# A change to a kernel

A Trainium2 kernel in Tile. Each change is traced through the code before it is run; then its result is given, and at the end why.

## The reference

~~~python
import numpy as np
import jax
import jax.numpy as jnp
def _softmax(x, axis=-1):
    return jax.nn.softmax(x, axis=axis)
def _gelu(x):
    return jax.nn.gelu(x, approximate=True)
def _silu(x):
    return jax.nn.silu(x)
def _sigmoid(x):
    return jax.nn.sigmoid(x)
def _layernorm(x, axis=-1, eps=1e-05):
    m = jnp.mean(x, axis=axis, keepdims=True)
    v = jnp.var(x, axis=axis, keepdims=True)
    return (x - m) / jnp.sqrt(v + eps)
def _scatter_add(tgt, idx, src, axis=0):
    return tgt.at[idx].add(src)
def _segment_sum(src, seg, n):
    return jax.ops.segment_sum(src, seg, n)
kernel_name = 'mk_cond_seq_d1_seqx_r2_8b4419'
def setup_inputs(seed: int=0):
    np.random.seed(seed)
    _w = jnp.asarray
    def _rec_inputs():
        import jax
        import jax.numpy as jnp
        _rk = jax.random.key(seed)
        x = -0.0003929 + 0.9999 * jax.random.normal(jax.random.fold_in(_rk, 1), (4, 1024, 512), jnp.float32)
        _lenS = 1024 - jax.random.randint(jax.random.fold_in(_rk, 7), (4,), 0, max(1, 1024 // 4) + 1, jnp.int32)
        _lenS2 = 1024 - jax.random.randint(jax.random.fold_in(_rk, 8), (4,), 0, max(1, 1024 // 4) + 1, jnp.int32)
        cond_256 = -0.0209273 + 1.04763 * jax.random.normal(jax.random.fold_in(_rk, 11), (4, 128), jnp.float32)
        return (x, cond_256)
    x, cond_256 = _rec_inputs()
    def _L0_cond_setup():
        import jax, jax.numpy as jnp
        import numpy as np
        EPS = 1e-06
        def act_quant(x):
            scale = 127.0 / jnp.clip(jnp.max(jnp.abs(x), axis=-1, keepdims=True), 1e-05, None)
            return jnp.clip(jnp.round(x * scale), -128.0, 127.0) / scale
        def weight_quant(w):
            scale = 1.0 / jnp.clip(jnp.mean(jnp.abs(w)), 1e-05, None)
            return jnp.clip(jnp.round(w * scale), -1.0, 1.0) / scale
        key = jax.random.key(seed)
        k0, k1, k2, k3, k4 = jax.random.split(key, 5)
        B, S, D, FF, C = (4, 2048, 512, 2048, 128)
        return {'x': jax.random.normal(k0, (B, S, D), jnp.float32), 'cond': jax.random.normal(k1, (B, C), jnp.float32), 'norm_w': jax.random.normal(k2, (D, C), jnp.float32) * 0.02, 'up_w': jax.random.normal(k3, (2 * FF, D), jnp.float32) * 0.02, 'down_w': jax.random.normal(k4, (D, FF), jnp.float32) * 0.02}
    _L0_cond_all = _L0_cond_setup()
    _L0_cond_in = {k: v for k, v in _L0_cond_all.items() if k in ('norm_w', 'up_w', 'down_w')}
    del _L0_cond_all
    return {'x': x, 'cond_256': cond_256, 'L0_cond_norm_w': _L0_cond_in['norm_w'], 'L0_cond_up_w': _L0_cond_in['up_w'], 'L0_cond_down_w': _L0_cond_in['down_w']}
def reference(x, cond_256, L0_cond_norm_w, L0_cond_up_w, L0_cond_down_w):
    import jax
    import jax.numpy as jnp
    def _L0_cond_ref(x, cond, norm_w, up_w, down_w):
        import jax, jax.numpy as jnp
        import numpy as np
        EPS = 1e-06
        def act_quant(x):
            scale = 127.0 / jnp.clip(jnp.max(jnp.abs(x), axis=-1, keepdims=True), 1e-05, None)
            return jnp.clip(jnp.round(x * scale), -128.0, 127.0) / scale
        def weight_quant(w):
            scale = 1.0 / jnp.clip(jnp.mean(jnp.abs(w)), 1e-05, None)
            return jnp.clip(jnp.round(w * scale), -1.0, 1.0) / scale
        scale = cond @ norm_w.T + 1.0
        ms = jnp.mean(x * x, axis=-1, keepdims=True)
        h = x * (scale[:, None, :] * jax.lax.rsqrt(ms + EPS))
        u = h @ up_w.T
        val, gate = jnp.split(u, 2, axis=-1)
        h = val * jax.nn.gelu(gate, approximate=False)
        hq = h + jax.lax.stop_gradient(act_quant(h) - h)
        wq = down_w + jax.lax.stop_gradient(weight_quant(down_w) - down_w)
        y = hq @ wq.T
        return y + x
    x = _L0_cond_ref(x, cond_256, L0_cond_norm_w, L0_cond_up_w, L0_cond_down_w)
    return x
_drawn_inputs = setup_inputs
def setup_inputs(seed=0):
    import zlib
    import numpy as np
    out = dict(_drawn_inputs(seed))
    spreads = {}
    factors = {}
    for name, (base, spread) in spreads.items():
        noise = np.random.default_rng([zlib.crc32(name.encode()), seed]).standard_normal(out[name].shape)
        drawn = base * np.exp(spread * noise) if base else spread * noise
        out[name] = jnp.asarray(drawn.astype(out[name].dtype))
    for name, factor in factors.items():
        out[name] = (out[name] * factor).astype(out[name].dtype)
    return out
~~~

## The kernel

This version passes the check below. Parts that the changes do not touch are left out, as marked.

~~~python
from contextlib import ExitStack
import concourse.bass as bass
import concourse.tile as tile
from concourse import bass_isa, mybir
from concourse.masks import make_identity
from concourse._compat import with_exitstack
F32 = mybir.dt.float32
F16 = mybir.dt.float16
BF16 = mybir.dt.bfloat16
F8 = mybir.dt.float8e4
I32 = mybir.dt.int32
AF = mybir.ActivationFunctionType
ALU = mybir.AluOpType
AX = mybir.AxisListType
PSUM = bass.MemoryType.PSUM
P = 128
EXPONENT = 0x7F800000
MAGIC = 1.5 * 2.0**23
EPS = 1e-6
W_UP = 2.0**12
X_UP = 2.0**8
C_ALL = 7
SX = {4: 0, 5: 1, 6: 2, 0: 3, 1: 4}
SY = {3: 0, 2: 1}
W_AT = {
# ... lines 26 to 38 left out
):
    nc = tc.nc
    PE, ACT, DVE, POOL, SP = nc.tensor, nc.scalar, nc.vector, nc.gpsimd, nc.sync
    B, S, D = x.shape
    C = cond.shape[1]
    FF = down_w.shape[1]
    TOK = 512
    HALF = D // 2
    NA = TOK // P
    NK = D // P
    NJ = FF // P
# ... lines 50 to 52 left out
    cpool = ctx.enter_context(tc.tile_pool(name="const", bufs=1))
    sm = ctx.enter_context(tc.tile_pool(name="small", bufs=2))
    wpool = ctx.enter_context(tc.tile_pool(name="work", bufs=2))
    psum = ctx.enter_context(tc.tile_pool(name="psum", bufs=2, space=PSUM))
    ident = cpool.tile([P, P], F32, name="ident")
    neghalf = cpool.tile([P, 4], F32, name="neghalf")
    DVE.memset(neghalf, -0.5)
    one = cpool.tile([P, 1], F32, name="one")
    DVE.memset(one, 1.0)
    ones = one.to_broadcast([P, P])
    R = cpool.tile([P, 2, NA * 2048], F32, name="R")
    M_AT = NA * C_ALL * HALF
    NSLOT = NJ + 2
    H = cpool.tile([P, NSLOT, 2, TOK], F32, name="H")
    wd = cpool.tile([P, 2, 4, NJ // 2, P], BF16, name="wd")
    wd8 = wd.bitcast(F8).rearrange("p c k j (o y) -> p c k j o y", y=2)
    SXY = cpool.tile([P, 2, 7, 2, HALF], F16, name="SXY")
# ... lines 70 to 83 left out
    def t_view(b):
        v = R[:, b % 2].bitcast(F16)[:, : NA * C_ALL * 2 * HALF]
        return v.rearrange("p (a c l k t) -> p a c l k t", a=NA, c=C_ALL, l=2, k=2)
    def q_view(b):
        v = R[:, b % 2].bitcast(BF16)
        return v.rearrange("p (a h j t) -> p a h j t", a=NA, h=2, j=NJ)
    def m_view(b, h):
        return R[:, b % 2, M_AT + TOK * h : M_AT + TOK * (h + 1)]
    XP = R[:, 0, 0:4096].bitcast(F16)
    XP = XP.rearrange("p (l k t) -> p l k t", l=2, k=NK)
# ... lines 94 to 97 left out
    def s_tile(g):
        if g >= NJ:
            return SXY[:, (g + 1) % 2]
        return S_more if g % 3 == 2 else SXY[:, g % 3]
    def h_slots(g, n=1):
        s = g % NSLOT
        return H[:, s : s + n]
    def pow2_floor(t):
        ti = t.bitcast(I32)
        DVE.tensor_scalar(ti, ti, EXPONENT, None, ALU.bitwise_and)
    def bank(tag, bufs, shape=None, name=None):
        return psum.tile(shape or [P, TOK], F32, name=name or tag, tag=tag, bufs=bufs)
    def po_bank(name, shape=None):
        return bank("po", 3, shape, name)
    scT = cpool.tile([P, NK, B], F32, name="scT")
    dx = cpool.tile([P, B], F32, name="dx")
    ux = cpool.tile([P, B], F32, name="ux")
# ... lines 115 to 119 left out
    def cond_load_rest():
        v = cond[1:].rearrange("b c -> (b c)").partition_broadcast(P)
        ACT.dma_start(out=cb[:, 1:].rearrange("p b c -> p (b c)"), in_=v)
    def cond_first_row():
        pc = bank("B", 1, name="pc")
        PE.matmul(pc[:, :C], ones[:1, :], cn, start=True, stop=True)
        return pc
    def cond_scale(b, rows):
        for k in range(NK):
            DVE.scalar_tensor_tensor(
                dots, nw[:, k], 1.0, rows[:, :C], ALU.mult, ALU.mult, accum_out=scT[:, k, b : b + 1]
            )
    def cond_scale_rest():
        n = B - 1
        v = H[:, 9:11].rearrange("p s h t -> p (s h t)")[:, : n * NK * C]
        v = v.rearrange("p (b k c) -> p b k c", b=n, k=NK)
        s = cb[:, 1:].rearrange("p b (o c) -> p b o c", o=1).to_broadcast([P, n, NK, C])
        w = nw.rearrange("p (o k) c -> p o k c", o=1).to_broadcast([P, n, NK, C])
        DVE.tensor_tensor(v, w, s, ALU.mult)
        DVE.tensor_reduce(scT[:, :, 1:].rearrange("p k b -> p b k"), v, AX.X, ALU.add)
    def cond_largest(b0, b1):
        v = scT[:, :, b0:b1]
        DVE.tensor_scalar(v, v, 1.0, None, ALU.add)
        mx = sm.tile([P, B], F32, name=f"mx_{b0}", tag="mx")[:, : b1 - b0]
        DVE.tensor_reduce(
            mx, v.rearrange("p k b -> p b k"), AX.X, ALU.max, apply_absolute_value=True
        )
        return mx
    def cond_over(mx, b0, b1, tag):
        pm = bank(tag, {"po": 3}.get(tag, 2), [B, P], f"pm_{b0}")[: b1 - b0]
        PE.transpose(pm, mx, ident)
        return pm
    def cond_range(pm, b0, b1):
        n = b1 - b0
        d4 = sm.tile([B, 1], F32, name=f"d4_{b0}", tag="d4")[:n]
        DVE.tensor_reduce(d4, pm, AX.X, ALU.max)
        DVE.tensor_scalar(d4, d4, 1e-30, None, ALU.max)
        pow2_floor(d4)
        dg = sm.tile([B, B], F32, name=f"dg_{b0}", tag="dg")[:n, :n]
        DVE.tensor_scalar(dg, ident[:n, :n], d4, 1.0 / X_UP, ALU.mult, ALU.mult)
        return dg
    def cond_spread(dg, b0, b1, tag):
        n = b1 - b0
        pd = bank(tag, {"po": 3}.get(tag, 2), [P, B], f"pd_{b0}")[:, :n]
        PE.matmul(pd, ones[:n, :], dg, start=True, stop=True)
        return pd
    def cond_undo(pd, b0, b1):
        DVE.reciprocal(ux[:, b0:b1], pd)
        if b0 == 0:
            DVE.tensor_scalar(scT[:, :, 0], scT[:, :, 0], ux[:, 0:1], None, ALU.mult)
        DVE.tensor_copy(dx[:, b0:b1], pd)
    def cond_rows():
        for b in range(1, B):
            SP.dma_start(out=rows_dram[b].rearrange("(k p) -> p k", p=P), in_=scT[:, :, b])
    def cond_load_scale(b):
        sc = wpool.tile([P, D], F32, name=f"sc_{b}", tag="sc", bufs=1)
        SP.dma_start(out=sc, in_=rows_dram[b].partition_broadcast(P))
        return sc
    def cond_bring(b, sc):
        DVE.tensor_scalar(sc, sc, ux[:, b : b + 1], None, ALU.mult)
    sw = cpool.tile([P, NJ, 2], F32, name="sw")
    sg0 = sm.tile([P, NJ, 2], F32, name="sg_0", tag="sg")
    up_v = up_w.rearrange("(t j p) d -> j p t d", t=2, p=P)
    W_SLOT = {1: 12, 2: 13, 0: 14}
    iv = {}
    pw = {}
    def wn(j):
        return H[:, W_SLOT[j % 3]]
    def wf(j):
        return H[:, 11 if j == 2 else 15 + j % 2].rearrange("p t (n f) -> p (t n) f", n=2)
    sf = H[:, 17].rearrange("p t (n f) -> p (t n) f", n=2)
    def w_load(j, ts=(1, 0)):
        for t in ts:
            SP.dma_start(out=wn(j)[:, t], in_=up_v[j][:, t])
    def w_largest(j, t0=0, t1=2):
        t = slice(t0, t1)
        am = sm.tile([P, 2], F32, name=f"wam_{j}_{t0}", tag="wam")[:, t]
        DVE.tensor_reduce(am, wn(j)[:, t], AX.X, ALU.max, apply_absolute_value=True)
        return am
    def w_factor(j, am, t0=0, t1=2):
        t = slice(t0, t1)
        pow2_floor(am)
        DVE.tensor_scalar(sw[:, j, t], am, 2.0**-100, 1.0 / W_UP, ALU.max, ALU.mult)
        if j not in iv:
            iv[j] = sm.tile([P, 2], F32, name=f"iv_{j}", tag="iv", bufs=3)
        DVE.reciprocal(iv[j][:, t], sw[:, j, t])
    def w_range(j, t0=0, t1=2):
        w_factor(j, w_largest(j, t0, t1), t0, t1)
    def w_gain(j):
        DVE.tensor_scalar(sg0[:, j, :], sw[:, j, :], dx[:, 0:1], None, ALU.mult)
    ROWS = 5
    def w_scale(j, ts=(1, 0), eng=None):
        eng = eng or (ACT if j >= ROWS else POOL)
        for t in ts:
            w, r = wn(j)[:, t], iv[j][:, t : t + 1]
            if eng is ACT:
                ACT.activation(w, w, AF.Copy, scale=r)
            else:
                eng.tensor_scalar(w, w, r, 1.0, ALU.mult, ALU.mult)
    def w_turn(j, banks=None, ts=(1, 0)):
        if j not in pw:
            pw[j] = banks or [po_bank(f"pw_{j}_{t}") for t in (1, 0)]
        for t in ts:
            n = 1 - t
            for k in range(NK):
                PE.transpose(
                    pw[j][n][:, k * P : (k + 1) * P], wn(j)[:, t, k * P : (k + 1) * P], ident
                )
    def a_parts(j):
        s = s_tile(j)
        return s[:, 3:5], s[:, 6] if j >= ROWS else A21[:, j % 3], s[:, 5]
    def w_row_parts(j):
        v = H[:, 15 + j % 2].bitcast(F16).rearrange("p t d -> p (t d)")
        v = v.rearrange("p (n w f) -> p n w f", n=4, w=2)
        f = wn(j).rearrange("p t (n f) -> p t n f", n=2)
        return (v[:, 0:2], f[:, 1]), (v[:, 2:3], f[:, 0, 1:2]), (v[:, 3:4], f[:, 0, 0:1])
    def w_rows(j):
        for o, f in w_row_parts(j):
            ACT.copy(o[:, :, 0], f)
        for o, f in w_row_parts(j):
            DVE.tensor_tensor(o[:, :, 1], f, o[:, :, 0], ALU.subtract)
        SP.dma_start_transpose(
            s_tile(j)[:, 3:7].rearrange("p n w (k f) -> p (n w k) f", k=2),
            H[:, 15 + j % 2].bitcast(F16).rearrange("p t d -> p (t d)"),
        )
    def w_high(j, ts=(1, 0)):
        gate, a21, a22 = a_parts(j)
        g, v = (p.rearrange("p (n f) -> p n f", n=2) for p in pw[j])
        if 1 in ts:
            ACT.copy(gate[:, :, 0], g)
        if 0 in ts:
            ACT.copy(a21[:, 0], v[:, 0])
            ACT.copy(a22[:, 0], v[:, 1])
    def w_low(j, ts=(1, 0)):
        gate, a21, a22 = a_parts(j)
        g, v = (p.rearrange("p (n f) -> p n f", n=2) for p in pw[j])
        if 1 in ts:
            DVE.tensor_tensor(gate[:, :, 1], g, gate[:, :, 0], ALU.subtract)
        if 0 in ts:
            DVE.tensor_tensor(a21[:, 1], v[:, 0], a21[:, 0], ALU.subtract)
            DVE.tensor_tensor(a22[:, 1], v[:, 1], a22[:, 0], ALU.subtract)
    def w_evac(j):
        for n in range(2):
            ACT.copy(wf(j)[:, 2 * n : 2 * n + 2].rearrange("p n f -> p (n f)"), pw[j][n])
    def s_sums(j):
        if j >= ROWS:
            v = wn(j).rearrange("p t (n f) -> p t n f", n=2)
            a11, a12, a21, a22 = v[:, 1, 0], v[:, 1, 1], v[:, 0, 0], v[:, 0, 1]
        else:
            a11, a12, a21, a22 = (wf(j)[:, n] for n in range(4))
        POOL.tensor_tensor(sf[:, 0], a21, a22, ALU.add)
        POOL.tensor_tensor(sf[:, 2], a11, a21, ALU.subtract)
        POOL.tensor_tensor(sf[:, 1], sf[:, 0], a11, ALU.subtract)
        POOL.tensor_tensor(sf[:, 3], a12, sf[:, 1], ALU.subtract)
    def s_parts(j):
        s = s_tile(j)
        s4 = A21[:, j % 3 : j % 3 + 1] if j >= ROWS else s[:, 6:7]
        return (s[:, 0:3], sf[:, 0:3]), (s4, sf[:, 3:4])
    def s_high(j):
        for s, f in s_parts(j):
            ACT.copy(s[:, :, 0], f)
    def s_low(j, eng):
        for s, f in s_parts(j):
            eng.tensor_tensor(s[:, :, 1], f, s[:, :, 0], ALU.subtract)
    def s_spill(j):
        if j < ROWS:
            SP.dma_start(out=s_dram[j], in_=s_tile(j).rearrange("p c w f -> p (c w f)"))
            return
        SP.dma_start(
            out=s_dram[j, :, :Y_AT], in_=s_tile(j)[:, 0:6].rearrange("p c w f -> p (c w f)")
        )
        SP.dma_start(
            out=s_dram[j, :, Y_AT:], in_=A21[:, j % 3].rearrange("p w f -> p (w f)")
        )
    Y_AT = 6 * 2 * HALF
    def s_load(g, c0, c1, turn=False):
        s, d = s_tile(g)[:, c0:c1], s_dram[g % NJ, :, c0 * 2 * HALF : c1 * 2 * HALF]
        if turn:
            SP.dma_start_transpose(s.rearrange("p c w (k f) -> p (c w k) f", k=2), d)
        else:
            SP.dma_start(out=s.rearrange("p c w f -> p (c w f)"), in_=d)
    def s_load_x(g):
        if g % NJ < ROWS:
            s_load(g, 0, 5)
        else:
            s_load(g, 3, 5)
            s_load(g, 0, 3, True)
    def s_load_y(g):
        if g % NJ < ROWS:
            s_load(g, 5, 7)
        else:
            s_load(g, 5, 6)
            s_load(g, 6, 7, True)
    wmean = cpool.tile([P, 1], F32, name="wmean")
    wsc = cpool.tile([P, 1], F32, name="wsc")
    wsum = cpool.tile([P, 2 * NK], F32, name="wsum")
    HF = FF // 2
    ND = 2 * NK
    def d_part(n):
        return R[:, 1, n * HF : (n + 1) * HF]
    def d_at(n):
        return n // 4 + 2 * (n % 2), n // 2 % 2, n % 2
    def d_load(n):
        c, u, _ = d_at(n)
        SP.dma_start(out=d_part(n), in_=down_w[c * P : (c + 1) * P, u * HF : (u + 1) * HF])
    def d_sum(n):
        jk = wpool.tile([P, HF], BF16, name=f"djk_{n}", tag="gm", bufs=1)
        ACT.activation(jk, d_part(n), AF.Abs, accum_out=wsum[:, n : n + 1])
    def d_total():
        part = sm.tile([P, 1], F32, name="wpart", bufs=1)
        DVE.tensor_reduce(part, wsum, AX.X, ALU.add)
        return part
    def d_mean(part):
        pm = po_bank("pmean", [P, 1])
        PE.matmul(pm, ones, part, start=True, stop=True)
        DVE.tensor_scalar(wmean, pm, 1.0 / (D * FF), 1e-5, ALU.mult, ALU.max)
        DVE.reciprocal(wsc, wmean)
    def d_round(n):
        dn = d_part(n)
        DVE.tensor_scalar(dn, dn, wsc, 1.0, ALU.mult, ALU.min)
        DVE.tensor_scalar(dn, dn, -1.0, MAGIC, ALU.max, ALU.add)
    tn = []
    def d_put(n):
        _, u, y = d_at(n)
        if y == 0:
            tn.append(wpool.tile([P, HF], BF16, name=f"tn_{n}", tag="v"))
        t8 = tn[-1].bitcast(F8).rearrange("p (f y) -> p f y", y=2)
        ACT.activation(t8[:, :, y], d_part(n), AF.Copy, bias=-MAGIC, saturate=False)
        if y:
            SP.dma_start_transpose(wd[:, n // 4, u], tn[-1])
    def w_block(name):
        k, y = W_AT[name]
        return wd8[:, :, k, :, :, y]
    D_SUMS = [("T1", "B12", "B11"), ("T2", "B22", "T1"), ("T3", "B22", "B12"), ("T4", "B21", "T2")]
    def d_sums(ns):
        for n, c in [(n, c) for n in ns for c in range(2)]:
            o, m, l = (w_block(name) for name in D_SUMS[n])
            DVE.tensor_tensor(o[:, c], m[:, c], l[:, c], ALU.subtract, saturate=False)
    def rsqrt(ssq, rs):
        DVE.tensor_scalar(ssq, ssq, 1.0 / D, EPS, ALU.mult, ALU.add)
        POOL.tensor_tensor(rs, ssq, neghalf[:, : rs.shape[-1]], ALU.pow)
    class Tokens:
        def __init__(self, b, a, at=None, nx_at=None):
            self.b, self.a = b, a
            if at is None:
                self.xn = wpool.tile([P, 2, D], F32, name=f"xn_{b}_{a}", tag="xn", bufs=1)
                self.xt = wpool.tile([P, 4, HALF], F32, name=f"xt_{b}_{a}", tag="xt", bufs=1)
            else:
                v = h_slots(at, 2)
                self.xn = v[:, 0]
                self.xt = v[:, 1].rearrange("p h (n d) -> p (h n) d", n=2)
            self.nx_at = nx_at
        def load(self):
            SP.dma_start(out=self.xn, in_=xv[self.b, self.a])
        def norm(self):
            b, a = self.b, self.a
            jk = self.xt.rearrange("p (h n) d -> p h (n d)", h=2)
            ssq = sm.tile([P, 2], F32, name=f"ssq_{b}_{a}", tag="ssq")
            self.rs = sm.tile([P, 2], F32, name=f"rs_{b}_{a}", tag="rs")
            for h in range(2):
                ACT.activation(
                    jk[:, h], self.xn[:, h], AF.Square, accum_out=ssq[:, h : h + 1]
                )
            rsqrt(ssq, self.rs)
        def scale(self, sc):
            xn, xt = self.xn, self.xt
            for h in range(2):
                if self.b == 1:
                    r = self.rs[:, h : h + 1]
                    DVE.scalar_tensor_tensor(xn[:, h], xn[:, h], r, sc, ALU.mult, ALU.mult)
                    continue
                ACT.activation(xn[:, h], xn[:, h], AF.Copy, scale=self.rs[:, h : h + 1])
                POOL.tensor_tensor(xn[:, h], xn[:, h], sc, ALU.mult)
            if self.b > 1:
                self.sums()
        def sums(self):
            xn, xt = self.xn, self.xt
            b11, b21 = xn[:, 0, :HALF], xn[:, 0, HALF:]
            b12, b22 = xn[:, 1, :HALF], xn[:, 1, HALF:]
            POOL.tensor_tensor(xt[:, 3], b22, b12, ALU.subtract)
            POOL.tensor_tensor(xt[:, 1], b12, b11, ALU.subtract)
            POOL.tensor_tensor(xt[:, 2], xt[:, 3], b11, ALU.add)
            POOL.tensor_tensor(xt[:, 0], b21, xt[:, 2], ALU.subtract)
        def parts(self):
            nx = self.nx
            return [
                (nx[:, 0:2], self.xn[:, 0].rearrange("p (c d) -> p c d", c=2)),
                (nx[:, 2:3], self.xn[:, 1:2, HALF:]),
                (nx[:, 3:7], self.xt),
            ]
        def high(self):
            if self.nx_at is None:
                self.nx = wpool.tile(
                    [P, C_ALL, 2, HALF], F16, name=f"nx_{self.b}_{self.a}", tag="nx", bufs=1
                )
            else:
                v = h_slots(self.nx_at, 2).bitcast(F16).rearrange("p s h t -> p (s h t)")
                self.nx = v[:, : C_ALL * 2 * HALF].rearrange(
                    "p (c l d) -> p c l d", c=C_ALL, l=2
                )
            for n, f in self.parts():
                ACT.copy(n[:, :, 0], f)
        def low(self, eng):
            for n, f in self.parts():
                eng.tensor_tensor(n[:, :, 1], f, n[:, :, 0], ALU.subtract)
        def turn(self):
            SP.dma_start_transpose(
                t_view(self.b)[:, self.a].rearrange("p c l k t -> p (c l k) t"),
                self.nx.rearrange("p c l d -> p (c l d)"),
            )
    TERMS = [(w, 1 - w, k) for w in (1, 0) for k in range(2)] + [(0, 0, k) for k in range(2)]
    def product(c, g, ps, start, stop):
        s = s_tile(g)[:, SX[c] if c in SX else 5 + SY[c]]
        s = s.rearrange("p w (k f) -> p w k f", k=2)
        tv = t_view(g // NJ)
        o = ps.rearrange("p (a t) -> p a t", t=P)
        for n, (w, l, k) in enumerate(TERMS):
            PE.matmul(
                o, s[:, w, k, :], tv[:, :, c, l, k, :],
                start=start and n == 0, stop=stop and n == len(TERMS) - 1,
                skip_group_check=True,
            )
    def plain(j, t, h, ps):
        gate, a21, a22 = a_parts(j)
        a = [gate[:, 0], gate[:, 1]] if t else [a21, a22]
        a = [v.rearrange("p w (k f) -> p w k f", k=2) for v in a]
        terms = [(w, 1 - w, k) for k in range(NK) for w in (1, 0)]
        high = [(0, 0, k) for k in range(NK)]
        terms = high + terms if j < 2 else terms + high
        for n, (w, l, k) in enumerate(terms):
            PE.matmul(
                ps, a[k // 2][:, w, k % 2, :], XP[:, l, k, h * TOK : (h + 1) * TOK],
                start=n == 0, stop=n == len(terms) - 1,
            )
    sg = {0: sg0}
    def gains(b):
        sg[b] = sm.tile([P, NJ, 2], F32, name=f"sg_{b}", tag="sg")
        DVE.tensor_scalar(sg[b], sw, dx[:, b : b + 1], None, ALU.mult)
    def gain(g, t):
        return sg[g // NJ][:, g % NJ, t : t + 1]
    def h_half(g, h):
        return h_slots(g)[:, 0, h]
    def nothing():
        pass
    def plain_half(j, h, between=nothing):
        pg = bank(*(("A", 2) if h or j == 1 else ("B", 1)), name=f"pg_{j}_{h}")
        plain(j, 1, h, pg)
        t1 = wpool.tile([P, TOK], F32, name=f"g_{j}_{h}", tag="t1")
        ACT.activation(t1, pg, AF.Gelu, scale=gain(j, 1))
        between()
        pv = bank("E", 2, name=f"pv_{j}_{h}")
        plain(j, 0, h, pv)
        DVE.scalar_tensor_tensor(h_half(j, h), pv, gain(j, 0), t1, ALU.mult, ALU.mult)
    def plain_first(between):
# ... lines 474 to 488 left out
        t1 = wpool.tile([P, TOK], F32, name="g_0_0", tag="t1")
# ... lines 490 to 494 left out
    ):
        up = g < B * NJ
        prev = live.pop(g - 1, None)
        def first_value():
            product(5, g, cur["A"], False, True)
            cur["t2"] = wpool.tile([P, TOK], F32, name=f"t2_{g}", tag="t2")
            ACT.copy(cur["t2"], cur["A"])
        early()
        if up:
# ... lines 504 to 510 left out
            cur["v"] = wpool.tile([P, TOK], F32, name=f"v_{g}", tag="v")
# ... lines 512 to 515 left out
            cur["t1"] = wpool.tile([P, TOK], F32, name=f"t1_{g}", tag="t1")
# ... lines 517 to 543 left out
    def pair_max(b, i, h):
        v = h_slots(b * NJ + 2 * i, 2)[:, :, h].rearrange("p j t -> p t j")
        m = m_view(b, h)
        if i == 0:
            return [lambda: DVE.tensor_reduce(m, v, AX.X, ALU.max, apply_absolute_value=True)]
        gm = []
        def largest():
            gm.append(wpool.tile([P, TOK], F32, name=f"gm_{b}_{i}_{h}", tag="gm", bufs=1))
            DVE.tensor_reduce(gm[0], v, AX.X, ALU.max, apply_absolute_value=True)
        return [largest, lambda: DVE.tensor_tensor(m, m, gm[0], ALU.max)]
    ready = sm.tile([P, 1], F32, name="ready", bufs=1)
    DVE.memset(ready, 0.0)
    def get_ready():
        POOL.partition_all_reduce(ready, ready, P, bass_isa.ReduceOp.max)
    def am_tile(b):
        return wpool.tile([P, 2 * TOK], F32, name=f"am_{b}", tag="am", bufs=1)
    def token_max(b, h, am):
        c = slice(h * TOK, (h + 1) * TOK)
        POOL.partition_all_reduce(am[:, c], m_view(b, h), P, bass_isa.ReduceOp.max)
    def token_scale(h, am):
        c = slice(h * TOK, (h + 1) * TOK)
        yield 0.5, lambda: DVE.tensor_scalar(
            am[:, c], am[:, c], 1e-5, 1.0 / 127.0, ALU.max, ALU.mult
        )
        def part(n):
            c = slice(n * P, (n + 1) * P)
            return lambda: DVE.reciprocal(am[:, c], am[:, c])
        for n in range(h * NA, (h + 1) * NA):
            yield 0.9, part(n)
    def token_turn(b, am, h0=0, h1=2):
        c = slice(h0 * TOK, h1 * TOK)
        SP.dma_start(out=am_dram[b : b + 1, c], in_=am[0:1, c])
    def token_undo(b, dq, h0=0, h1=2):
        n = slice(h0 * NA, h1 * NA)
        v = am_dram[b : b + 1, h0 * TOK : h1 * TOK].rearrange("o (n p) -> p (o n)", p=P)
        SP.dma_start(out=dq[:, n], in_=v)
        def bring():
            DVE.reciprocal(dq[:, n], dq[:, n])
            DVE.tensor_scalar(dq[:, n], dq[:, n], wmean, None, ALU.mult)
        return bring
    def grid_of(b, i, h):
        return h_slots(b * NJ + 2 * i, 2)[:, :, h], q_view(b)[:, :, h, 2 * i : 2 * i + 2]
    def by_tile(v):
        return v.rearrange("p j (a t) -> p a j t", a=NA)
    def quant_scale(b, i, h, s):
        v, _ = grid_of(b, i, h)
        r = s[:, h * TOK : (h + 1) * TOK].rearrange("p (o t) -> p o t", o=1)
        DVE.tensor_tensor(v, v, r.to_broadcast([P, 2, TOK]), ALU.mult)
    def quant_round(b, i, h):
        v, q = grid_of(b, i, h)
        DVE.tensor_scalar(q, by_tile(v), MAGIC, MAGIC, ALU.add, ALU.subtract)
    def quant_up(b, i, h):
        v, _ = grid_of(b, i, h)
        ACT.activation(v, v, AF.Copy, bias=MAGIC)
    def quant_down(b, i, h):
        v, q = grid_of(b, i, h)
        ACT.activation(q, by_tile(v), AF.Copy, bias=-MAGIC)
    def rows_of(b, h, a):
        r = b * S + h * TOK + a * P
        return slice(r, r + P)
    def down_load(b, h, a):
        xr = wpool.tile([P, D], F32, name=f"xr_{b}_{h}_{a}", tag="xr")
        SP.dma_start(out=xr, in_=xf[rows_of(b, h, a), :])
        return xr
    def down_mm(b, h, a, po, js, y0=0, y1=2):
        q = q_view(b)
        n = NJ // 2
        for j in js:
            PE.matmul(
                po.rearrange("p (y c o) -> p y c o", c=2, o=P),
                q[:, a, h, j],
                wd8[:, :, j // n, j % n, :, y0:y1].rearrange("p c o y -> p y c o"),
                start=j == 0, stop=j == NJ - 1,
            )
    def down_end(b, h, a, po, xr, dq, c=slice(None), eng=SP):
        n = h * NA + a
        DVE.scalar_tensor_tensor(xr, po, dq[:, n : n + 1], xr, ALU.mult, ALU.add)
        eng.dma_start(out=of[rows_of(b, h, a), c], in_=xr)
    class Pair:
        def __init__(self, b, a):
            self.b, self.a = b, a
            self.s = {}
        def part(self, h, u, dt=BF16):
            v = R[:, self.b % 2].bitcast(dt)
            v = v.rearrange("p (a h u n) -> p a h u n", a=NA, h=2, u=2)
            return v[:, self.a, h, u]
        def sum1(self, place):
            self.s[1] = place.bitcast(BF16)
            DVE.tensor_tensor(self.s[1], self.part(1, 0), self.part(1, 1), ALU.add)
        def sums(self, place2=None, place4=None):
            a11, a12, a21 = self.part(0, 0), self.part(0, 1), self.part(1, 0)
            self.s[2] = place2.bitcast(F16) if place2 is not None else self.part(0, 0, F16)
            self.s[4] = place4.bitcast(F16) if place4 is not None else self.part(0, 1, F16)
            DVE.tensor_tensor(a21, a11, a21, ALU.subtract)
            DVE.tensor_tensor(self.s[2], self.s[1], a11, ALU.subtract)
            DVE.tensor_tensor(self.s[4], a12, self.s[2], ALU.subtract)
            self.s[3] = a21
        def product(self, w, name, bank, half, start, stop, both=False):
            w = w.rearrange("p (j t) -> p j t", t=P)
            t = w_block(name)
            n = NJ // 2
            for j in range(n):
                m, po = t[:, :, j], bank[:, half * HALF : (half + 1) * HALF]
                po = po.rearrange("p (c o) -> p c o", c=2)
                if both and j == 0:
                    m = m.rearrange("p (y c) o -> p y c o", y=1).to_broadcast([P, 2, 2, P])
                    po = bank.rearrange("p (y c o) -> p y c o", y=2, c=2)
                PE.matmul(
                    po, w[:, j], m, start=start and j == 0, stop=stop and j == n - 1,
                    skip_group_check=True,
                )
        def first(self, banks):
            self.banks = k1, _, k3 = banks
            self.product(self.part(0, 0), "B11", k1, 1, True, True, True)
            ACT.copy(k1[:, :HALF], k1[:, HALF:])
            self.product(self.s[1], "T1", k3, 0, True, True)
            self.product(self.part(0, 1), "B21", k1, 0, False, True)
        def third(self, xrs, dq):
            k1, k2, k3 = self.banks
            self.xrs, self.dq = xrs, dq
            self.product(self.s[2], "T2", k1, 1, False, True)
            ACT.copy(k2[:, HALF:], k1[:, HALF:])
            for h in range(2):
                self.onto(h, k3[:, :HALF], slice(HALF, D))
        def fourth(self):
            k1, k2, _ = self.banks
            self.product(self.s[4], "B22", k1, 1, False, True)
            self.product(self.s[3], "T3", k2, 1, False, True)
            ACT.copy(k2[:, :HALF], k2[:, HALF:])
            self.onto(0, k1, slice(None))
        def fifth(self):
            k2 = self.banks[1]
            self.product(self.part(1, 1), "T4", k2, 0, False, True)
            self.onto(1, k2, slice(None))
            for h in range(2):
                SP.dma_start(out=of[rows_of(self.b, h, self.a), :], in_=self.xrs[h])
        def onto(self, h, v, c):
            n = h * NA + self.a
            xr = self.xrs[h][:, c]
            DVE.scalar_tensor_tensor(xr, v, self.dq[:, n : n + 1], xr, ALU.mult, ALU.add)
    ctx.enter_context(tc.manual_schedule())
    start_t = sm.tile([P, 1], F32, name="start_t", bufs=1)
    eps = sm.tile([P, 1], F32, name="eps", bufs=1)
    DVE.memset(eps, EPS)
    ACT.dma_start(out=cn, in_=cond[0:1])
    SP.dma_start(out=nw, in_=norm_w.rearrange("(k p) c -> p k c", p=P))
    ACT.activation(start_t, one, AF.Sqrt)
    X0 = H[:, 4:8].rearrange("p s h d -> p (s h) d")
    def first_load(n, m=1):
        SP.dma_start(
            out=X0[:, n : n + m],
            in_=xf[n * P : (n + m) * P, :].rearrange("(s p) d -> p s d", p=P),
        )
    ssq0 = sm.tile([P, 8], F32, name="ssq0", bufs=1)
    rs0 = sm.tile([P, 8], F32, name="rs0", bufs=1)
    def first_sum(n, eng=ACT):
        v, j, a = X0[:, n], junk[:, n % 4], ssq0[:, n : n + 1]
        if eng is ACT:
            ACT.activation(j, v, AF.Square, accum_out=a)
        else:
            eng.scalar_tensor_tensor(j, v, 1.0, v, ALU.mult, ALU.mult, accum_out=a)
    def rsqrt_start(t, y):
        z = sm.tile([P, NA], F32, name="newton", bufs=1)
        ACT.activation(z, t, AF.Sqrt, scale=1.0 / D, bias=eps)
        DVE.tensor_scalar(t, t, 1.0 / D, EPS, ALU.mult, ALU.add)
        DVE.reciprocal(y, z)
        DVE.tensor_tensor(z, y, y, ALU.mult)
        DVE.scalar_tensor_tensor(z, z, -0.5, t, ALU.mult, ALU.mult)
        DVE.scalar_tensor_tensor(y, z, 1.5, y, ALU.add, ALU.mult)
    def first_scale(n, eng):
        r = rs0[:, n : n + 1]
        if eng is ACT:
            ACT.activation(X0[:, n], X0[:, n], AF.Copy, scale=r)
        else:
            eng.tensor_scalar(X0[:, n], X0[:, n], r, 1.0, ALU.mult, ALU.mult)
    def first_turn(n, pts):
        for k in range(NK):
            c = (n % NA) * P
            PE.transpose(pts[k][:, c : c + P], X0[:, n, k * P : (k + 1) * P], ident)
    def first_high(h, k, pt):
        c = slice(h * TOK, (h + 1) * TOK)
        ACT.activation(XP[:, 0, k, c], pt, AF.Copy, scale=scT[:, k, 0:1])
    def first_low(h, k, pt, eng=DVE):
        c = slice(h * TOK, (h + 1) * TOK)
        eng.scalar_tensor_tensor(
            XP[:, 1, k, c], pt, scT[:, k, 0:1], XP[:, 0, k, c], ALU.mult, ALU.subtract
        )
    def keep_warm(n):
        pz = bank("A", 2, name="pz")
        for i in range(n):
            PE.matmul(pz, warm[:, :P], warm, start=True, stop=True)
    first_load(0, 2)
    first_load(2, 2)
    w_load(0)
    w_load(1)
    first_load(4, 2)
    first_load(6, 2)
    w_load(2)
    keep_warm(3)
    pc = cond_first_row()
    keep_warm(5)
    cond_scale(0, pc)
    mx = cond_largest(0, 1)
    pm = cond_over(mx, 0, 1, "A")
    for n in range(NA):
        first_sum(n)
    keep_warm(2)
    pd = cond_spread(cond_range(pm, 0, 1), 0, 1, "A")
    keep_warm(7)
    am = w_largest(0, 1, 2)
    rsqrt_start(ssq0[:, 0:NA], rs0[:, 0:NA])
    for n, eng in ((3, DVE), (0, ACT), (2, POOL), (1, ACT)):
        first_scale(n, eng)
    w_factor(0, am, 1, 2)
    w_scale(0, (1,))
    cond_undo(pd, 0, 1)
    ptx = [po_bank(f"ptx_0_{k}") for k in range(3)] + [bank("A", 2, name="ptx_0_3")]
    for n in (3, 0, 2, 1):
        first_turn(n, ptx)
    w_turn(0, [bank("E", 2, name=f"pw_0_{t}") for t in (1, 0)], (1,))
    first_high(0, 0, ptx[0])
    w_high(0, (1,))
    w_range(0, 0, 1)
    w_low(0, (1,))
    w_scale(0, (0,))
    w_gain(0)
    first_high(0, 1, ptx[1])
    first_high(0, 2, ptx[2])
    first_high(0, 3, ptx[3])
    cond_load_rest()
    w_range(1)
    w_gain(1)
    w_scale(1, (0,))
    first_low(0, 0, ptx[0])
    def second_part():
        w_turn(0, ts=(0,))
        w_high(0, (0,))
        w_low(0, (0,))
        w_scale(1, (1,), ACT)
        for k in range(1, NK):
            first_low(0, k, ptx[k])
        ACT.activation(start_t, neghalf[:, 0:1], AF.Gelu)
    D_LOAD = {0: (4, 5), 1: (6, 7), 2: (0, 1), 3: (2, 3)}
    D_SUM = {1: (4, 5), 2: (6, 7), 3: (0, 1), 4: (2, 3)}
    D_ROUND = {5 + n: n for n in range(ND)}
    TOKENS = {6: 0, 8: 1, 10: 2, 12: 3}
    PAIRS = {
        3: [(0, 0), (0, 1)], 4: [(1, 0), (1, 1)], 6: [(2, 0)], 7: [(2, 1)],
        14: [(3, 0), (3, 1), (4, 0), (4, 1)], 15: [(5, 0), (5, 1), (6, 0), (6, 1)],
    }
    toks = {}
    def s_all(j):
        s_high(j)
        s_low(j, POOL)
        s_spill(j)
    def first_batch(j, sc):
        if j + 4 < NJ:
            w_load(j + 4)
        for n in D_LOAD.get(j, ()):
            d_load(n)
        if j in TOKENS:
            t = toks[j] = toks[j + 1] = Tokens(1, TOKENS[j])
            t.load()
        if j - 2 in TOKENS:
            toks[j - 2].turn()
        t = toks.get(j)
        odd = t is not None and j not in TOKENS
        n = j + 2
        rows = ROWS <= n < NJ
        if j + 1 < ROWS:
            s_sums(j + 1)
        elif rows:
            s_sums(n)
        if odd:
            t.sums()
        if j + 3 < NJ:
            w_range(j + 3)
            w_gain(j + 3)
        if j == 5:
            part = d_total()
        plain_half(j, 0)
        if j + 3 < NJ:
            w_scale(j + 3)
        if j == 3:
            pd = cond_spread(dg, 1, B, "po")
            cond_undo(pd, 1, B)
            cond_rows()
        if t and not odd:
            t.norm()
        pairs = PAIRS.get(j, ())
        for i, h in pairs[:2]:
            for f in pair_max(0, i, h):
                f()
        if j + 1 < ROWS:
            s_all(j + 1)
        elif rows:
            s_all(n)
        if n < ROWS:
            w_turn(n)
            w_high(n)
            w_evac(n)
            w_low(n)
        if t and not odd:
            t.scale(sc)
        if odd:
            t.high()
            t.low(DVE)
        if j in D_ROUND and j > 5:
            d_round(D_ROUND[j])
        plain_half(j, 1)
        if j == 5:
            d_mean(part)
        if ROWS <= j + 3 < NJ:
            w_rows(j + 3)
        if rows and j + 1 < ROWS:
            s_sums(n)
            s_all(n)
        if j == 5:
            d_round(D_ROUND[j])
        for i, h in pairs[2:]:
            for f in pair_max(0, i, h):
                f()
        for n in D_SUM.get(j, ()):
            d_sum(n)
        if j - 1 in D_ROUND:
            d_put(D_ROUND[j - 1])
        if j in (NJ - 3, NJ - 1):
            s_load_x(NJ + (j - NJ + 3) // 2)
            s_load_y(NJ + (j - NJ + 3) // 2)
    def second_slot():
        w_turn(1)
        w_high(1)
        w_low(1, (1,))
        w_range(2)
        w_gain(2)
        w_scale(2)
        w_low(1, (0,))
    def third_slot():
        w_turn(2)
        w_high(2)
        w_low(2)
        w_evac(2)
        first_scale(4, ACT)
        first_scale(5, DVE)
        first_scale(6, ACT)
        first_scale(7, DVE)
    def other_half():
        ptx = [po_bank(f"ptx_1_{k}") for k in range(3)] + [bank("A", 2, name="ptx_1_3")]
        for n in range(NA, 2 * NA):
            first_turn(n, ptx)
        for k in range(NK):
            first_high(1, k, ptx[k])
            first_low(1, k, ptx[k])
    plain_first({6: second_part, 16: second_slot})
    w_load(3)
    w_evac(0)
    w_evac(1)
    first_sum(4)
    first_sum(5)
    first_sum(6, DVE)
    first_sum(7, DVE)
    rsqrt(ssq0[:, 4:8], rs0[:, 4:8])
    plain_half(1, 0, third_slot)
    w_load(4)
    s_sums(0)
    w_range(3)
    w_gain(3)
    plain_half(2, 0, other_half)
    w_load(5)
    w_scale(3)
    s_all(0)
    s_sums(1)
    for n in D_LOAD[0] + D_LOAD[1]:
        d_load(n)
    cond_scale_rest()
    mx = cond_largest(1, B)
    plain_half(0, 1)
    w_range(4)
    w_gain(4)
    w_scale(4)
    s_all(1)
    s_sums(2)
    w_turn(3)
    w_high(3)
    w_evac(3)
    w_low(3)
    pm = cond_over(mx, 1, B, "po")
    plain_half(1, 1)
    w_load(6)
    for n in D_LOAD[2]:
        d_load(n)
    w_range(5)
    w_gain(5)
    dg = cond_range(pm, 1, B)
    w_scale(5)
    s_all(2)
    s_sums(3)
    for n in D_SUM[1]:
        d_sum(n)
    w_turn(4)
    w_high(4)
    w_evac(4)
    w_low(4)
    plain_half(2, 1)
    s_all(3)
    w_rows(5)
    for n in D_SUM[2]:
        d_sum(n)
    for j in range(3, NJ):
        if j == 5:
            sc = cond_load_scale(1)
        if j == 6:
            cond_bring(1, sc)
        first_batch(j, sc if j >= 5 else None)
    PIECES = [
        (0, 0), (0, 1), (1, 0), (1, 1), (2, 0), (2, 1), (3, 1), (4, 1), (5, 1), (6, 1), (7, 1),
        (3, 0), (4, 0), (5, 0), (6, 0), (7, 0),
    ]
    BY_VECTOR = {(0, 0), (0, 1), (1, 0), (4, 0), (6, 0), (7, 0), (7, 1)}
    DOWN = {10: 0, 11: 1, 12: 2, 13: 3}
    SLOT_US = 9.07
    PAIR_US = 6.2 - 5.1
    D_SUM_AT = {(1, 9): ((0,), (2,)), (1, 10): ((1,), (3,))}
    D_SUM_US = 2.3
    OWN_US = 3.0
    class Filler:
        def __init__(self):
            self.items = []
        def add(self, slot, cost, f, due=None):
            self.items.append((slot, cost, f, due))
        def run(self, now, budget):
            n = 0
            while n < len(self.items):
                slot, cost, f, due = self.items[n]
                assert due is None or now <= due, (now, due)
                if slot > now or (cost > budget and due != now):
                    n += 1
                    if slot <= now:
                        break
                    continue
                del self.items[n]
                budget -= cost
                f(now)
            return budget
    AFTER = {"x": "y", "y": "z"}
    def after(now, n=1):
        j, p = now
        for _ in range(n):
            j, p = (j, AFTER[p]) if p in AFTER else (j + 1, "x")
        return j, p
    def add_pair(dve, act, b, i, h, at, then=None):
        steps = pair_max(b, i, h)
        for n, f in enumerate(steps):
            def go(now, f=f, last=n == len(steps) - 1):
                f()
                if last and then:
                    then(now)
            dve.add(at, 1.25 if n == 0 else 0.72, go)
    def add_pieces(dve, act, b, s, pieces, at):
        for i, h in pieces:
            slot = min(2 * i + 2, min(DOWN) - (2 if h else 1))
            def go(now, i=i, h=h, slot=slot):
                quant_scale(b, i, h, s)
                if (i, h) in BY_VECTOR:
                    quant_round(b, i, h)
                else:
                    act.add(after(now), 1.05, lambda now: quant_up(b, i, h), (slot, "y"))
                    act.add(after(now), 1.05, lambda now: quant_down(b, i, h), (slot, "y"))
            cost = 1.29 + (0.8 if (i, h) in BY_VECTOR else 0)
            dve.add(at, cost, go, (slot, "z" if (i, h) in BY_VECTOR else "x"))
    def old_places(a):
        if a == 0:
            v = wpool.tile([P, 2, D], F32, name="sq_0", tag="xn", bufs=1)
            u = wpool.tile([P, 4, HALF], F32, name="sr_0", tag="xt", bufs=1)
            return v[:, 0], v[:, 1], u.rearrange("p n d -> p (n d)")[:, :D]
        if a == 1:
            v = wpool.tile([P, C_ALL, 2, HALF], F16, name="sq_1", tag="nx", bufs=1)
            v = v.rearrange("p c l d -> p (c l d)").bitcast(F32)
            return [v[:, n * D : (n + 1) * D] for n in range(3)]
        v = h_slots(B * NJ, 2).rearrange("p s h t -> p (s h) t")
        return [v[:, n] for n in range(3)]
    state = {}
    for b in range(1, B):
        dve, act = Filler(), Filler()
        gains(b)
        am = am_tile(b - 1)
        dq = state[b - 1] = sm.tile([P, 2 * NA], F32, name=f"dq_{b}", tag="dq")
        last_pair = NJ // 2 - 1
        for h in range(2):
            add_pair(
                dve, act, b - 1, last_pair, h, (0, "xz"[h]),
                lambda now, h=h: token_max(b - 1, h, am),
            )
        for h in range(2):
            for cost, f in token_scale(h, am):
                dve.add((1, "x"), cost, lambda now, f=f: f())
        add_pieces(dve, act, b - 1, am, PIECES, (2, "x"))
        for i in range(NJ // 2 - 1):
            for h in range(2):
                add_pair(dve, act, b, i, h, (2 * i + 3, "x"))
        steps = {}
        pairs = {}
        if b + 1 < B:
            sc = cond_load_scale(b + 1)
            bring = lambda b=b, sc=sc: cond_bring(b + 1, sc)
            steps[1, "z"] = [(bring, (0.4, 0))]
            p0 = b * NJ + 12
            plan = [
                (None, p0, ((6, "z"), (7, "x"), (7, "y"), (9, "y"), (10, "x"), (10, "z"))),
                (p0 + 4, None, ((9, "y"), (10, "x"), (10, "y"), (11, "y"), (12, "x"), (12, "x"))),
                (None, None, ((10, "y"), (11, "x"), (11, "y"), (13, "x"), (13, "y"), (13, "z"))),
                (p0 + 2, p0 + 4, ((9, "z"), (12, "x"), (12, "y"), (14, "x"), (14, "y"), (14, "z"))),
            ]
            for a, (at, nx_at, places) in enumerate(plan):
                def make(a=a, at=at, nx_at=nx_at, b=b):
                    toks[a] = Tokens(b + 1, a, at, nx_at)
                    toks[a].load()
                fs = [
                    make,
                    lambda a=a: toks[a].norm(),
                    lambda a=a, sc=sc: toks[a].scale(sc),
                    lambda a=a: toks[a].high(),
                    lambda a=a: toks[a].low(DVE),
                    lambda a=a: toks[a].turn(),
                ]
                costs = ((0, 0), (0, 1.6), (0, 1.5), (0, 2.1), (2.6, 0), (0, 0))
# ... lines 1070 to 1084 left out
            def run(p):
                nonlocal left
                for f, _ in steps.get((j, p), ()):
                    f()
                if p == "x":
                    cap = min(left, 3.9 - mine["x"][0] - (0 if down else mine["y"][0] + more))
                    left -= cap - dve.run((j, p), cap)
                elif p == "z":
                    left = dve.run((j, p), left)
                if p != "z":
                    act.run((j, p), act_left[p] - mine[p][1])
            def early():
                if down:
                    pair.first([po_bank(f"po_{b}_{a}_{n}") for n in range(3)])
                    pair.sums()
                d_sums(early_sums)
            def next_pair():
                if b + 1 < B and j + 1 in DOWN:
                    pairs[j + 1] = Pair(b - 1, DOWN[j + 1])
                    pairs[j + 1].sum1(h_slots(g + 1)[:, 0, 0])
            def more_sums():
                d_sums(late_sums)
                next_pair()
# ... lines 1108 to 1112 left out
            def loads():
                if NJ + 2 <= g + 2 < B * NJ:
                    s_load_x(g + 2)
                if NJ + 2 <= g + 1 < B * NJ:
                    s_load_y(g + 1)
            def late():
                if b == 1 and j + 1 == min(DOWN):
                    banks = [po_bank(f"po_set_{n}") for n in range(3)]
                    PE.matmul(
                        banks[1].rearrange("p (a t) -> p a t", t=P),
                        s_tile(g + 1)[:, 0, 0, :P], t_view(b)[:, :, 0, 0, 0, :],
                        start=True, stop=True,
                    )
# ... lines 1126 to 1146 left out
    dq = sm.tile([P, 2 * NA], F32, name="dq_end", tag="dq")
    last = NJ // 2 - 1
    XO = SXY.rearrange("p s c w f -> p (s c w f)").bitcast(F32)
    OLD_AT = {(0, 1): 1792, (1, 1): 2304, (0, 2): 2816, (1, 2): 0, (0, 3): 512}
    old_x = {}
    def old_load(h, a):
        if (h, a) in OLD_AT:
            at = OLD_AT[h, a]
            xr = XO[:, at : at + D]
            SP.dma_start(out=xr, in_=xf[rows_of(b - 1, h, a), :])
        else:
            xr = down_load(b - 1, h, a)
        old_x[h, a] = xr
    old = [pairs[a] for a in range(3)]
    def old_banks(a):
        if a % 2 == 0:
            return [po_bank(f"po_{b}_{a}_{n}") for n in range(3)]
        return [bank(t, 1 if t == "B" else 2, name=f"po_{b}_{a}_{t}") for t in "BAE"]
    def old_first(a):
        old[a].first(old_banks(a))
    def old_third(a):
        old[a].third([old_x[h, a] for h in range(2)], state[b - 1])
# ... lines 1169 to 1171 left out
    def half_max(h):
        for f in pair_max(b, last, h):
            f()
        token_max(b, h, am)
# ... lines 1176 to 1190 left out
    def half_steps(h):
        for i in range(NJ // 2):
            yield lambda i=i: quant_scale(b, i, h, am)
            if i in ((1, 4, 7) if h else (2, 5)):
                yield lambda i=i: quant_round(b, i, h)
            else:
                def rounds(i=i):
                    quant_up(b, i, h)
                    quant_down(b, i, h)
                yield rounds
    XR = R[:, (b - 1) % 2, 0 : 2 * NA * D].rearrange("p (n d) -> p n d", d=D)
    def last_loads():
        for n in range(2 * NA):
            SP.dma_start(out=XR[:, n], in_=xf[rows_of(b, n // NA, n % NA), :])
# ... lines 1205 to 1261 left out
_INS = ["x", "cond_256", "L0_cond_norm_w", "L0_cond_up_w", "L0_cond_down_w"]
_OUTS = [((4, 1024, 512), "float32")]
def kernel(**inputs):
# ... lines 1265 to 1271 left out
    for name in _INS:
        a = _np.ascontiguousarray(inputs[name])
        arrays[f"in_{name}_dram"] = a
        args.append(nc.dram_tensor(f"in_{name}_dram", a.shape, _mybir.dt.from_np(a.dtype), kind="ExternalInput").ap())
    for i, (shape, dtype) in enumerate(_OUTS):
        dt = _mybir.dt.from_np(_np.dtype(dtype))
        args.append(nc.dram_tensor(f"out_{i}_dram", shape, dt, kind="ExternalOutput").ap())
# ... lines 1279 to 1284 left out
~~~

## The check

Each version is built for the chip and then run in the instruction-level simulator with its race detector on. The run must end, and the outputs must be finite and agree with the reference within bounds. A version can fail by a data race, a semaphore race, a deadlock, NaN or inf, wrong values, a read of memory that it has not written, or a refusal by the build. The simulator fills memory that was never written with NaN and refuses most reads of bytes that still belong to an earlier tile. Tile gives a tile its slot at its first write; tiles of one tag take their slots in the order in which the code first writes them, while other ready work may be reordered; a deadlock over slots is found when the kernel is built.

## Change 1, to the kernel above

~~~diff
--- before.py
+++ after.py
@@ -801,11 +801,6 @@
             w_load(j + 4)
         for n in D_LOAD.get(j, ()):
             d_load(n)
-        if j in TOKENS:
-            t = toks[j] = toks[j + 1] = Tokens(1, TOKENS[j])
-            t.load()
-        if j - 2 in TOKENS:
-            toks[j - 2].turn()
         t = toks.get(j)
         odd = t is not None and j not in TOKENS
         n = j + 2
@@ -845,9 +840,15 @@
             w_low(n)
         if t and not odd:
             t.scale(sc)
+        if j - 1 in D_ROUND:
+            d_put(D_ROUND[j - 1])
         if odd:
             t.high()
             t.low(DVE)
+            t.turn()
+        if j + 1 in TOKENS:
+            toks[j + 1] = toks[j + 2] = Tokens(1, TOKENS[j + 1])
+            toks[j + 1].load()
         if j in D_ROUND and j > 5:
             d_round(D_ROUND[j])
         plain_half(j, 1)
@@ -865,8 +866,6 @@
                 f()
         for n in D_SUM.get(j, ()):
             d_sum(n)
-        if j - 1 in D_ROUND:
-            d_put(D_ROUND[j - 1])
         if j in (NJ - 3, NJ - 1):
             s_load_x(NJ + (j - NJ + 3) // 2)
             s_load_y(NJ + (j - NJ + 3) // 2)
~~~

### Trace

1. The hunks.
 - Hunk 1: removes from the top of `first_batch` the creation and load of `Tokens(1, a)` at j = 6, 8, 10, 12 and the `turn()` at j = 8, 10, 12, 14. Buffers: tags xn, xt, nx (bufs=1), and R[:, 1] through `t_view(1)`.
 - Hunk 2: between `t.scale(sc)` and `d_round`, puts `d_put(D_ROUND[j-1])` first, then high, low, `turn()` at odd j, then creation and load of the next Tokens at j = 5, 7, 9, 11.
 - Hunk 3: removes the `d_put` at the end of the batch (reads R[:, 1], writes tag v and `wd`).

2. Names. `toks.get(j)` is now read before creation in the same batch. At j=5, keys 6 and 7 are set, so j=6 finds token 0 (not odd) and j=7 finds it as odd. At j=7, `t` is already bound to token 0; keys 8 and 9 are then filled without touching `t`. At j=11, keys 12 and 13 are set. At j=13, `j + 1` is 14, not in TOKENS. At j=14 and 15 the result is None. Every token is still normed and scaled at even j, and summed and split at odd j, where it is now turned too. The moved lines do not rebind `n`, so `s_sums(n)` below keeps j+2.

3. Does `turn()` overwrite down weights that are still needed? `d_part(n)` is R[:, 1], floats 1024n to 1024(n+1). `t_view(1)[:, a]` holds 7*2*256 = 3584 F16 values, which is 1792 floats: [1792a, 1792(a+1)).
 - a=0, [0,1792): parts 0 and 1. The turn is at j=7, and `D_ROUND[6]` is 1, so `d_put(1)` stands before it in that batch; `d_put(0)` ran at j=6.
 - a=1, [1792,3584): parts 1, 2, 3. The turn is at j=9, after `d_put(3)`, since `D_ROUND[8]` is 3.
 - a=2, [3584,5376): parts 3, 4, 5. The turn is at j=11, after `d_put(5)`.
 - a=3, [5376,7168): parts 5 and 6. The turn is at j=13, after `d_put(7)`.
 The moved `d_put` is what closes this. With it still at the batch end, part 1 would have been lost.

4. Does a later `d_round` hit turned data? After the turn at j=7, `d_round(2)` touches [2048,3072), above 1792. At j=9, `d_round(4)` touches [4096,5120), above 3584. At j=11, `d_round(6)` touches [6144,7168), above 5376. At j=13 there is none. No overlap.

5. Is each part rounded before its earlier `d_put`? `d_round(0)` runs late in j=5 and `d_put(0)` in j=6. `d_round(1)` runs in j=6 after `d_put(0)`, and `d_put(1)` in j=7. The last pair is `d_round(7)` at j=12 and `d_put(7)` at j=13. `d_mean` at j=5 precedes all of them. The sums at j=3 and 4 have read the raw weights.

6. Tag v. Even n allocates `tn`, odd n fills the other bytes of each pair, then the transpose reads it. Order 0, 1, ..., 7 is unchanged, two slots of 2048 bytes. The transpose is still issued after both ACT writes.

7. Tags xn and xt, one slot each. Token 1's load at j=7 is traced after token 0's `high()` (ACT), `low(DVE)` and the POOL `sums()`. These are the last accesses of xn and xt, since `turn()` reads only nx. The DMA therefore has only earlier instructions to wait for. xt is first written by `norm()` at j=8, also after that `low`. The first load, at j=5, meets an empty xn slot in the printed lines.

8. Tag nx. Token 0's nx is read by the turn at j=7 and the next `high()` is at j=9. The release precedes the next first write.

9. Could SP wait in a circle? Its order at j=7 is: `d_put(1)` transpose (waits for ACT), turn (waits for `low` on DVE, and for ACT's read of R), token 1's load (waits for the same batch's readers), then `w_rows(10)`. ACT's `high` needs POOL's `sums` from the top of the batch, and DVE's `low` needs ACT's `high`. None of these depends on a later SP instruction. The `w_load(11)` that later work needs is already at the top of the batch. No cycle.

10. Transposes. The Trainium skill's DMA page warns that transposes in flight from two streams corrupt each other. `d_put`, `turn` and `w_rows` all issue on SP, so they form a single stream, and each destination differs (`wd`, `t_view(1)`, `s_tile`).

11. Consumers. `t_view(1)` is needed only from g = NJ, after j=15. `sc` is loaded at j=5 and brought before `first_batch(6)`, while the first `scale(sc)` is in j=6. The left-out `slot` and `plain_first` lines run outside these batches and are not guessed at.

12. Forecast: the riskiest new access is the turn at j=7 over floats 1024 to 1792 of R[:, 1], closed by `d_put(D_ROUND[j - 1])` placed ahead of it. No fault was found, so a pass is expected.

Verdict before the run: it passes the check (chance of passing: 91 in 100).

### Result

The version passed the check.

## Why change 1 passed

A near version produced NaN or inf:

~~~text
NonfiniteError: wd_74 has 98304 nonfinite elements, 75%
~~~

From that version to this one:

~~~diff
--- before.py
+++ after.py
@@ -841,4 +841,6 @@
         if t and not odd:
             t.scale(sc)
+        if j - 1 in D_ROUND:
+            d_put(D_ROUND[j - 1])
         if odd:
             t.high()
@@ -865,6 +867,4 @@
         for n in D_SUM.get(j, ()):
             d_sum(n)
-        if j - 1 in D_ROUND:
-            d_put(D_ROUND[j - 1])
         if j in (NJ - 3, NJ - 1):
             s_load_x(NJ + (j - NJ + 3) // 2)
~~~

The riskiest place is R[:, 1], which holds the rounded down weights until `d_put` reads them and then receives the turned tokens. `d_part(1)` is floats 1024 to 2048. `t_view(1)[:, 0]` takes 7*2*256 = 3584 F16 values, or floats 0 to 1792.

Both are due at j = 7. `d_put(D_ROUND[j - 1])` with `D_ROUND[6]` = 1 stands before `t.turn()`, so part 1 is read first. Tile orders the later write behind that read. The same line puts parts 3 and 5 ahead of the turns at j = 9 and 11.

In the near version `d_put` stood at the end of the batch, after the turn. Tile kept that order too, so nothing raced, but `d_put(1)` read token F16 bits as F32. Adding `bias=-MAGIC` with `saturate=False` sent them far outside the F8 range.

The message fits by count. The F8 plane that one part fills in `wd[:, n // 4, u]` holds 128*1024 = 131072 elements, and the overlap 1024 to 1792 is 768 of 1024 columns: 98304, the reported 75%. Part 3 would lose 512 columns and part 5 would lose 256, so part 1 is likely the one named. The rule comes from the code: traced order decides which contents a reader of reused bytes gets.

On a chip. No chip run of this version is shown, and a pass in the simulator leaves that open.

The trace in hindsight. Step 3 decided it: it computed the overlap of each turned token with the down parts and named the moved `d_put` as what saves part 1. The near run confirms that. Recounted, the ranges 0 to 1792, 1792 to 3584, 3584 to 5376 and 5376 to 7168 hold, as do the `d_put` batches 7, 9, 11 and 13. Step 9's list of SP's order at j = 7 is incomplete: `s_all(9)` issues the two `s_spill(9)` transfers ahead of the `d_put(1)` transpose. They wait only for earlier work, so its conclusion stands. The pass also settles the doubts of steps 7 to 9 on the slots of xn, xt and nx and on a circle through SP, as far as the build and simulator go. No step rested on a left-out line; step 11 set `slot` and `plain_first` aside.

To carry over. When a write into a reused buffer is moved earlier in a loop, compute its byte range per trip and check that every reader of the old contents in that range is traced before it, because automatic ordering preserves whichever order the code gives.
